# AdaLN transformer block: causal RoPE attention and a thresholded mixture of experts

A Trainium2 kernel in Tile, and a series of changes to it. Each change is traced through the code, then its result is given.

A `setup` stage computes the modulation vectors with matmuls, stores shift and scale in `modT`, and folds the two gates into `woG` and `gb_bc`, while all expert weights are loaded once into `weights`. For each batch, `attention` handles blocks of two 128-row tiles: layer norm, QKV projection, rotary embedding, causal softmax against the growing `kT` and `v`, output projection into `x_t`, second norm and expert gating. `experts` then runs all eight experts over the 256 rows of a block; the loop issues the attention of the next block before the experts of the previous one. TensorE writes `psum`, `psum_h` and `psum_y`; VectorE, ScalarE and GpSimd do the elementwise work, and GpSimd touches only SBUF. The framework orders accesses by each tile's recorded reads and writes, and a slot of a tag passes to its next tile only after every access to the earlier tile.

## The reference

~~~python
import numpy as np
import jax
import jax.numpy as jnp
def _softmax(x, axis=-1):
    return jax.nn.softmax(x, axis=axis)
def _gelu(x):
    return jax.nn.gelu(x, approximate=True)
def _silu(x):
    return jax.nn.silu(x)
def _sigmoid(x):
    return jax.nn.sigmoid(x)
def _layernorm(x, axis=-1, eps=1e-05):
    m = jnp.mean(x, axis=axis, keepdims=True)
    v = jnp.var(x, axis=axis, keepdims=True)
    return (x - m) / jnp.sqrt(v + eps)
def _scatter_add(tgt, idx, src, axis=0):
    return tgt.at[idx].add(src)
def _segment_sum(src, seg, n):
    return jax.ops.segment_sum(src, seg, n)
kernel_name = 'mk_adaln_d1_jaxref_r4_1923bd'
def setup_inputs(seed: int=0):
    np.random.seed(seed)
    _w = jnp.asarray
    def _L0_attn_setup():
        import jax, jax.numpy as jnp
        import numpy as np
        D = 256
        HS = 128
        NKV = 2
        def apply_rope(x):
            d = x.shape[-1]
            T = x.shape[-2]
            positions = jnp.arange(0, d, 2, dtype=jnp.float32)
            theta = 10000.0 ** (-2.0 * positions / d)
            angles = jnp.arange(T, dtype=jnp.float32)[:, None] * theta[None, :]
            cos, sin = (jnp.cos(angles), jnp.sin(angles))
            xr = x.reshape(x.shape[:-1] + (d // 2, 2))
            out = jnp.stack([xr[..., 0] * cos - xr[..., 1] * sin, xr[..., 1] * cos + xr[..., 0] * sin], axis=-1)
            return out.reshape(x.shape)
        key = jax.random.key(seed)
        k1, k2, k3, k4, k5 = jax.random.split(key, 5)
        B, T = (4, 512)
        x = jax.random.normal(k1, (B, T, D), dtype=jnp.float32)
        s = 1.0 / np.sqrt(D)
        Wq = jax.random.normal(k2, (NKV, HS, D), dtype=jnp.float32) * s
        Wk = jax.random.normal(k3, (HS, D), dtype=jnp.float32) * s
        Wv = jax.random.normal(k4, (HS, D), dtype=jnp.float32) * s
        Wo = jax.random.normal(k5, (D, NKV * HS), dtype=jnp.float32) * (1.0 / np.sqrt(NKV * HS))
        return {'x': x, 'Wq': Wq, 'Wk': Wk, 'Wv': Wv, 'Wo': Wo}
    _L0_attn_in = _L0_attn_setup()
    def _L0_ffn_setup():
        import jax, jax.numpy as jnp
        import numpy as np
        MAX_THRESHOLD = 0.125
        key = jax.random.key(seed)
        ks = jax.random.split(key, 5)
        B, S, D, FF, E = (2, 512, 256, 1024, 8)
        sd = 1.0 / np.sqrt(D)
        sf = 1.0 / np.sqrt(FF)
        return {'inputs': jax.random.normal(ks[0], (B, S, D), dtype=jnp.float32), 'Wg': jax.random.normal(ks[1], (D, E), dtype=jnp.float32) * sd, 'bg': jnp.zeros((E,), dtype=jnp.float32), 'Wt': jax.random.normal(ks[2], (D, 1), dtype=jnp.float32) * sd, 'bt': jnp.zeros((1,), dtype=jnp.float32), 'W1': jax.random.normal(ks[3], (E, D, FF), dtype=jnp.float32) * sd, 'b1': jnp.zeros((E, FF), dtype=jnp.float32), 'W2': jax.random.normal(ks[4], (E, FF, D), dtype=jnp.float32) * sf, 'b2': jnp.zeros((E, D), dtype=jnp.float32)}
    _L0_ffn_in = _L0_ffn_setup()
    _L0_c = _w((lambda *s: np.random.randn(*s).astype(np.float32) * 0.05)(2, 256))
    _L0_wmod = _w((lambda *s: np.random.randn(*s).astype(np.float32) * 0.05)(256, 6 * 256) * 256 ** (-0.5))
    _d = {'L0_attn_x': _L0_attn_in['x'], 'L0_attn_Wq': _L0_attn_in['Wq'], 'L0_attn_Wk': _L0_attn_in['Wk'], 'L0_attn_Wv': _L0_attn_in['Wv'], 'L0_attn_Wo': _L0_attn_in['Wo'], 'L0_ffn_Wg': _L0_ffn_in['Wg'], 'L0_ffn_bg': _L0_ffn_in['bg'], 'L0_ffn_Wt': _L0_ffn_in['Wt'], 'L0_ffn_bt': _L0_ffn_in['bt'], 'L0_ffn_W1': _L0_ffn_in['W1'], 'L0_ffn_b1': _L0_ffn_in['b1'], 'L0_ffn_W2': _L0_ffn_in['W2'], 'L0_ffn_b2': _L0_ffn_in['b2'], 'L0_c': _L0_c, 'L0_wmod': _L0_wmod}
    _x0 = _d['L0_attn_x']
    _d['L0_attn_x'] = jax.random.normal(jax.random.fold_in(jax.random.key(seed), 1), (2, 2048, 256), dtype=_x0.dtype)
    del _x0
    return _d
def reference(L0_attn_x, L0_attn_Wq, L0_attn_Wk, L0_attn_Wv, L0_attn_Wo, L0_ffn_Wg, L0_ffn_bg, L0_ffn_Wt, L0_ffn_bt, L0_ffn_W1, L0_ffn_b1, L0_ffn_W2, L0_ffn_b2, L0_c, L0_wmod):
    def _L0_attn_ref(x, Wq, Wk, Wv, Wo):
        import jax, jax.numpy as jnp
        import numpy as np
        D = 256
        HS = 128
        NKV = 2
        def apply_rope(x):
            d = x.shape[-1]
            T = x.shape[-2]
            positions = jnp.arange(0, d, 2, dtype=jnp.float32)
            theta = 10000.0 ** (-2.0 * positions / d)
            angles = jnp.arange(T, dtype=jnp.float32)[:, None] * theta[None, :]
            cos, sin = (jnp.cos(angles), jnp.sin(angles))
            xr = x.reshape(x.shape[:-1] + (d // 2, 2))
            out = jnp.stack([xr[..., 0] * cos - xr[..., 1] * sin, xr[..., 1] * cos + xr[..., 0] * sin], axis=-1)
            return out.reshape(x.shape)
        B, T, _ = x.shape
        k = apply_rope(x @ Wk.T)
        v = x @ Wv.T
        q = jnp.einsum('btd,hkd->bhtk', x, Wq)
        q = apply_rope(q)
        scale = HS ** (-0.5)
        scores = jnp.einsum('bhtk,bsk->bhts', q, k) * scale
        causal = jnp.tril(jnp.ones((T, T), dtype=bool))
        scores = jnp.where(causal, scores, -jnp.inf)
        w = jax.nn.softmax(scores, axis=-1)
        out = jnp.einsum('bhts,bsk->bhtk', w, v)
        out = out.transpose(0, 2, 1, 3).reshape(B, T, NKV * HS)
        return out @ Wo.T
    def _L0_ffn_ref(inputs, Wg, bg, Wt, bt, W1, b1, W2, b2):
        import jax, jax.numpy as jnp
        import numpy as np
        MAX_THRESHOLD = 0.125
        x = inputs.reshape(-1, inputs.shape[-1])
        gate = jax.nn.softmax(x @ Wg + bg, axis=-1)
        thr = jax.nn.sigmoid(x @ Wt + bt) * MAX_THRESHOLD
        adapted = gate - thr
        mask = (adapted >= 0).astype(x.dtype)
        w = adapted * mask
        s = jnp.sum(w, axis=-1, keepdims=True)
        s = jnp.where(s == 0, jnp.ones_like(s), s)
        w = w / s
        h = jax.nn.gelu(jnp.einsum('td,edf->etf', x, W1) + b1[:, None, :])
        eo = jnp.einsum('etf,efd->etd', h, W2) + b2[:, None, :]
        out = jnp.einsum('te,etd->td', w, eo)
        return out.reshape(inputs.shape)
    x = L0_attn_x
    mod = (_silu(L0_c) @ L0_wmod).reshape(L0_c.shape[0], 6, 1, -1)
    sa, ca, ga, sb, cb, gb = (mod[:, 0], mod[:, 1], mod[:, 2], mod[:, 3], mod[:, 4], mod[:, 5])
    ga = (2 * (ga >= 0) - 1) * jnp.maximum(jnp.abs(ga), 0.25)
    gb = (2 * (gb >= 0) - 1) * jnp.maximum(jnp.abs(gb), 0.25)
    h = _layernorm(x, axis=-1) * (1 + ca) + sa
    x = x + ga * _L0_attn_ref(h, L0_attn_Wq, L0_attn_Wk, L0_attn_Wv, L0_attn_Wo)
    h = _layernorm(x, axis=-1) * (1 + cb) + sb
    x = x + gb * _L0_ffn_ref(h, L0_ffn_Wg, L0_ffn_bg, L0_ffn_Wt, L0_ffn_bt, L0_ffn_W1, L0_ffn_b1, L0_ffn_W2, L0_ffn_b2)
    return x
~~~

## The kernel

This version passes the check below.

~~~python
from contextlib import ExitStack
import numpy as np
import concourse.bass as bass
import concourse.tile as tile
from concourse import mybir
from concourse.bass import ds, ts
from concourse.masks import make_causal_mask, make_identity
from concourse._compat import with_exitstack
F32 = mybir.dt.float32
AF = mybir.ActivationFunctionType
ALU = mybir.AluOpType
AX = mybir.AxisListType
P = 128
B, T, D = 2, 2048, 256
HS, NH = 128, 2
E, FF = 8, 1024
KD = D // P
NF = FF // P
NT = T // P
TB = 2
NB = NT // TB
SC = 512
EPS = 1e-5
MASKED = -3.0e38
@with_exitstack
def adaln_block_kernel(ctx, tc, x, wqkvT, woT, wgt, bgt, w1, b1T, w2, b2, cT, wmod, rope, out):
    nc = tc.nc
    PSUM = bass.MemoryType.PSUM
    const = ctx.enter_context(tc.tile_pool(name="const", bufs=1))
    wpool = ctx.enter_context(tc.tile_pool(name="weights", bufs=1))
    psum = ctx.enter_context(tc.tile_pool(name="psum", bufs=4, space=PSUM))
    psum_h = ctx.enter_context(tc.tile_pool(name="psum_h", bufs=2, space=PSUM))
    psum_y = ctx.enter_context(tc.tile_pool(name="psum_y", bufs=1, space=PSUM))
    def ps_tile(name):
        return psum.tile([P, 512], F32, tag="ps", name=name)
    ident = const.tile([P, P], F32, name="ident")
    make_identity(nc, ident)
    mask = const.tile([P, P], F32, name="mask")
    make_causal_mask(nc, mask, mask_val=MASKED)
    neg_half = const.tile([P, 1], F32, name="neg_half")
    nc.gpsimd.memset(neg_half, -0.5)
    wqkv_sb = const.tile([P, KD, 4 * HS], F32, name="wqkv_sb")
    wgt_sb = const.tile([P, KD, E + 1], F32, name="wgt_sb")
    bgt_sb = const.tile([P, E + 1], F32, name="bgt_sb")
    b1_sb = const.tile([P, E * NF], F32, name="b1_sb")
    b2_sb = const.tile([E, D], F32, name="b2_sb")
    modT = const.tile([P, 12, B], F32, name="modT")
    gb_bc = const.tile([P, B, D], F32, name="gb_bc")
    woG = const.tile([P, B, NH, D], F32, name="woG")
    with tc.tile_pool(name="setup", bufs=1) as setup:
        c_sb = setup.tile([P, KD, B], F32, name="c_sb")
        nc.sync.dma_start(c_sb, cT.rearrange("(k p) b -> p k b", p=P))
        wmod_sb = setup.tile([P, KD, 6 * D], F32, name="wmod_sb")
        for k in range(KD):
            nc.sync.dma_start(wmod_sb[:, k, :], wmod[k * P : (k + 1) * P, :])
        nc.sync.dma_start(wqkv_sb, wqkvT.rearrange("(k p) f -> p k f", p=P))
        wo_sb = setup.tile([P, NH, D], F32, name="wo_sb")
        nc.sync.dma_start(wo_sb, woT.rearrange("(h p) d -> p h d", p=P))
        nc.sync.dma_start(wgt_sb, wgt.rearrange("(k p) e -> p k e", p=P))
        nc.sync.dma_start(bgt_sb, bgt.partition_broadcast(P))
        nc.sync.dma_start(b1_sb, b1T)
        nc.sync.dma_start(b2_sb, b2)
        sc = setup.tile([P, KD, B], F32, name="sc")
        nc.scalar.activation(sc, c_sb, AF.Silu)
        pm = ps_tile("pm")
        for j in range(12):
            for k in range(KD):
                nc.tensor.matmul(
                    pm[:, j * B : (j + 1) * B],
                    wmod_sb[:, k, j * P : (j + 1) * P],
                    sc[:, k, :],
                    start=(k == 0),
                    stop=(k == KD - 1),
                )
        nc.vector.tensor_copy(modT.rearrange("p j b -> p (j b)"), pm[:, : 12 * B])
        for which in (1, 4):
            nc.vector.tensor_scalar(
                modT[:, KD * which : KD * (which + 1), :],
                modT[:, KD * which : KD * (which + 1), :],
                1.0, None, ALU.add,
            )
        sc_bc = setup.tile([P, KD, B, P], F32, name="sc_bc")
        nc.vector.tensor_copy(sc_bc, sc.unsqueeze(3).to_broadcast([P, KD, B, P]))
        for b in range(B):
            pg = ps_tile(f"pg{b}")
            for g, which in enumerate((2, 5)):
                for k in range(KD):
                    nc.tensor.matmul(
                        pg[:, g * D : (g + 1) * D],
                        sc_bc[:, k, b, :],
                        wmod_sb[:, k, which * D : (which + 1) * D],
                        start=(k == 0),
                        stop=(k == KD - 1),
                    )
            g_sb = setup.tile([P, 2 * D], F32, name=f"g_sb{b}")
            nc.vector.tensor_copy(g_sb, pg)
            sign = setup.tile([P, 2 * D], F32, name=f"sign{b}")
            nc.vector.tensor_scalar(sign, g_sb, 0.0, 2.0, ALU.is_ge, ALU.mult)
            size = setup.tile([P, 2 * D], F32, name=f"size{b}")
            nc.vector.scalar_tensor_tensor(size, g_sb, -1.0, g_sb, ALU.mult, ALU.max)
            nc.vector.tensor_scalar(size, size, 0.25, None, ALU.max)
            ga = setup.tile([P, D], F32, name=f"ga{b}")
            nc.vector.scalar_tensor_tensor(
                ga, sign[:, :D], 1.0, size[:, :D], ALU.subtract, ALU.mult
            )
            nc.vector.scalar_tensor_tensor(
                gb_bc[:, b, :], sign[:, D:], 1.0, size[:, D:], ALU.subtract, ALU.mult
            )
            for h in range(NH):
                nc.vector.tensor_tensor(woG[:, b, h, :], wo_sb[:, h, :], ga, ALU.mult)
    w1_sb, w2_sb = [], []
    for e in range(E):
        w1_e = wpool.tile([P, KD, FF], F32, tag=f"w1_{e}", name=f"w1_{e}")
        w2_e = wpool.tile([P, NF, D], F32, tag=f"w2_{e}", name=f"w2_{e}")
        nc.scalar.dma_start(w1_e, w1[e].rearrange("(k p) f -> p k f", p=P))
        nc.scalar.dma_start(w2_e, w2[e].rearrange("(f p) d -> p f d", p=P))
        w1_sb.append(w1_e)
        w2_sb.append(w2_e)
    kv = ctx.enter_context(tc.tile_pool(name="kv", bufs=1))
    xp = ctx.enter_context(tc.tile_pool(name="xp", bufs=5))
    work = ctx.enter_context(tc.tile_pool(name="work", bufs=2))
    sp = ctx.enter_context(tc.tile_pool(name="sp", bufs=8))
    gp = ctx.enter_context(tc.tile_pool(name="gp", bufs=4))
    small = ctx.enter_context(tc.tile_pool(name="small", bufs=4))
    def normed(x_t, b, scale_at, shift_at, dst, u):
        st = small.tile([P, 6], F32, tag="st", name=f"st{u}")
        nc.vector.bn_stats(st, x_t)
        mv = small.tile([P, 2], F32, tag="mv", name=f"mv{u}")
        nc.vector.bn_aggr(mv, st)
        rstd = small.tile([P, 1], F32, tag="rstd", name=f"rstd{u}")
        nc.gpsimd.tensor_scalar(rstd, mv[:, 1:2], EPS, None, ALU.add)
        nc.gpsimd.tensor_tensor(rstd, rstd, neg_half, ALU.pow)
        xn = work.tile([P, D], F32, tag="xn", name=f"xn{u}")
        nc.vector.tensor_scalar(xn, x_t, mv[:, 0:1], rstd, ALU.subtract, ALU.mult)
        pt = ps_tile(f"pxn{u}")
        for k in range(KD):
            nc.tensor.transpose(pt[:, ts(k, P)], xn[:, ts(k, P)], ident)
        for k in range(KD):
            nc.vector.tensor_scalar(
                dst[:, k, :],
                pt[:, ts(k, P)],
                modT[:, KD * scale_at + k, b : b + 1],
                modT[:, KD * shift_at + k, b : b + 1],
                ALU.mult,
                ALU.add,
            )
    def attention_tile(b, i, kT, v, h2T, t):
        u = f"_{b}_{i}"
        x_t = xp.tile([P, D], F32, tag="x", name=f"x{u}")
        nc.sync.dma_start(x_t, x[b, ts(i, P), :])
        cs = work.tile([P, HS], F32, tag="cs", name=f"cs{u}")
        nc.sync.dma_start(cs, rope[ts(i, P), :])
        hT = work.tile([P, KD, P], F32, tag="hT", name=f"hT{u}", bufs=1)
        normed(x_t, b, 1, 0, hT, f"a{u}")
        pq = ps_tile(f"pq{u}")
        for k in range(KD):
            nc.tensor.matmul(
                pq, hT[:, k, :], wqkv_sb[:, k, :], start=(k == 0), stop=(k == KD - 1)
            )
        nc.scalar.copy(v[:, i, :], pq[:, 3 * HS :])
        pairs = pq[:, : 3 * HS].rearrange("p (h j two) -> p h j two", h=3, two=2)
        cos = cs[:, : HS // 2].unsqueeze(1).to_broadcast([P, 3, HS // 2])
        sin = cs[:, HS // 2 :].unsqueeze(1).to_broadcast([P, 3, HS // 2])
        t1 = work.tile([P, 3, HS // 2, 2], F32, tag="t1", name=f"t1{u}", bufs=1)
        t2 = work.tile([P, 3, HS // 2, 2], F32, tag="t2", name=f"t2{u}", bufs=1)
        for z in range(2):
            nc.vector.tensor_tensor(t1[:, :, :, z], pairs[:, :, :, z], cos, ALU.mult)
            nc.vector.tensor_tensor(t2[:, :, :, z], pairs[:, :, :, 1 - z], sin, ALU.mult)
        nc.gpsimd.tensor_tensor(t1[:, :, :, 0], t1[:, :, :, 0], t2[:, :, :, 0], ALU.subtract)
        nc.gpsimd.tensor_tensor(t1[:, :, :, 1], t1[:, :, :, 1], t2[:, :, :, 1], ALU.add)
        rot = t1.rearrange("p h j two -> p (h j two)")
        pr = ps_tile(f"pr{u}")
        for h in range(3):
            nc.tensor.transpose(pr[:, ts(h, P)], rot[:, ts(h, P)], ident)
        nc.scalar.copy(kT[:, ts(i, P)], pr[:, 2 * P : 3 * P])
        qT = work.tile([P, NH, P], F32, tag="qT", name=f"qT{u}")
        nc.scalar.copy(qT.rearrange("p h t -> p (h t)"), pr[:, : NH * P])
        n = (i + 1) * P
        nch = (n + SC - 1) // SC
        scale = float(HS) ** -0.5
        probs, rden = [], []
        for h in range(NH):
            mx = small.tile([P, 5], F32, tag="mx", name=f"mx{u}_{h}")
            s_h = []
            for c in range(nch):
                w = min(SC, n - c * SC)
                pscore = ps_tile(f"psc{u}_{h}_{c}")
                nc.tensor.matmul(
                    pscore[:, :w], qT[:, h, :], kT[:, ds(c * SC, w)], start=True, stop=True
                )
                s = sp.tile([P, SC], F32, tag="s", name=f"s{u}_{h}_{c}")
                free = w if c < nch - 1 else w - P
                if free:
                    nc.vector.tensor_scalar(
                        s[:, :free], pscore[:, :free], 1.0, None, ALU.mult, ALU.max,
                        accum_out=mx[:, c : c + 1],
                    )
                if c == nch - 1:
                    col = c + 1 if free else c
                    nc.vector.tensor_tensor(s[:, free:w], pscore[:, free:w], mask, ALU.add)
                    nc.vector.reduce_max(mx[:, col : col + 1], s[:, free:w], axis=AX.X)
                s_h.append((s, w))
            nmx = small.tile([P, 1], F32, tag="nmx", name=f"nmx{u}_{h}")
            nc.vector.tensor_reduce(nmx, mx[:, : col + 1], AX.X, ALU.max, negate=True)
            nc.vector.tensor_scalar(nmx, nmx, scale, None, ALU.mult)
            den = small.tile([P, 4], F32, tag="den", name=f"den{u}_{h}")
            for c, (s, w) in enumerate(s_h):
                nc.scalar.activation(
                    s[:, :w], s[:, :w], AF.Exp, bias=nmx, scale=scale,
                    accum_out=den[:, c : c + 1],
                )
            rd = small.tile([P, 1], F32, tag="rd", name=f"rd{u}_{h}")
            nc.vector.reduce_sum(rd, den[:, :nch], axis=AX.X)
            nc.vector.reciprocal(rd, rd)
            probs.append(s_h)
            rden.append(rd)
        pav = ps_tile(f"pav{u}")
        for c0 in range(0, i + 1, 2):
            m = min(2, i + 1 - c0)
            ptr = ps_tile(f"ptr{u}_{c0}").rearrange("p (c h t) -> p c h t", c=2, h=NH)
            for j in range(m):
                for h in range(NH):
                    s = probs[h][(c0 + j) * P // SC][0]
                    nc.tensor.transpose(
                        ptr[:, j, h, :], s[:, ds((c0 + j) * P % SC, P)], ident
                    )
            pT = work.tile([P, 2, NH, P], F32, tag="pT", name=f"pT{u}_{c0}")
            nc.vector.tensor_copy(pT[:, :m], ptr[:, :m])
            for j in range(m):
                nc.tensor.matmul(
                    pav[:, : NH * P],
                    v[:, c0 + j, :],
                    pT[:, j].rearrange("p h t -> p (h t)"),
                    start=(c0 + j == 0),
                    stop=(c0 + j == i),
                )
        aT = work.tile([P, NH, P], F32, tag="aT", name=f"aT{u}", bufs=1)
        nc.scalar.copy(aT.rearrange("p h t -> p (h t)"), pav[:, : NH * P])
        po = ps_tile(f"po{u}")
        for h in range(NH):
            nc.tensor.matmul(
                po[:, ts(h, D)], aT[:, h, :], woG[:, b, h, :], start=True, stop=True
            )
        for h in range(NH):
            nc.vector.scalar_tensor_tensor(
                x_t, po[:, ts(h, D)], rden[h], x_t, ALU.mult, ALU.add
            )
        hT2 = h2T[:, :, ts(t, P)]
        normed(x_t, b, 4, 3, hT2, f"f{u}")
        pl = ps_tile(f"pl{u}")
        for k in range(KD):
            nc.tensor.matmul(
                pl[:, : E + 1], hT2[:, k, :], wgt_sb[:, k, :], start=(k == 0), stop=(k == KD - 1)
            )
        lg = small.tile([P, E + 1], F32, tag="lg", name=f"lg{u}")
        nc.vector.tensor_tensor(lg, pl[:, : E + 1], bgt_sb, ALU.add)
        ngm = small.tile([P, 1], F32, tag="ngm", name=f"ngm{u}")
        nc.vector.tensor_reduce(ngm, lg[:, :E], AX.X, ALU.max, negate=True)
        ge = small.tile([P, E], F32, tag="ge", name=f"ge{u}")
        gs = small.tile([P, 1], F32, tag="gs", name=f"gs{u}")
        nc.scalar.activation(ge, lg[:, :E], AF.Exp, bias=ngm, accum_out=gs)
        thr = small.tile([P, 1], F32, tag="thr", name=f"thr{u}")
        nc.scalar.activation(thr, lg[:, E:], AF.Tanh, scale=0.5)
        nc.vector.tensor_scalar(thr, thr, 0.0625, 0.0625, ALU.mult, ALU.add)
        nc.vector.reciprocal(gs, gs)
        nc.vector.tensor_scalar(ge, ge, gs, thr, ALU.mult, ALU.subtract)
        nc.vector.tensor_scalar(ge, ge, 0.0, None, ALU.max)
        ws = small.tile([P, 1], F32, tag="ws", name=f"ws{u}")
        nc.vector.reduce_sum(ws, ge, axis=AX.X)
        nc.vector.scalar_tensor_tensor(ws, ws, 0.0, ws, ALU.is_equal, ALU.add)
        nc.vector.reciprocal(ws, ws)
        wts = small.tile([P, E], F32, tag="wts", name=f"wts{u}")
        nc.vector.tensor_scalar(wts, ge, ws, None, ALU.mult)
        pw = ps_tile(f"pw{u}")
        nc.tensor.transpose(pw[:E, :P], wts, ident)
        wT = small.tile([E, P], F32, tag="wT", name=f"wT{u}", bufs=2)
        nc.scalar.copy(wT, pw[:E, :P])
        pb = ps_tile(f"pb{u}")
        nc.tensor.matmul(pb[:, :D], wT, b2_sb, start=True, stop=True)
        acc = work.tile([P, D], F32, tag="acc", name=f"acc{u}", bufs=4)
        nc.scalar.copy(acc, pb[:, :D])
        return x_t, wts, acc
    def attention(b, n, kT, v):
        h2T = work.tile([P, KD, TB * P], F32, tag="h2T", name=f"h2T_{b}_{n}")
        return h2T, [attention_tile(b, n * TB + t, kT, v, h2T, t) for t in range(TB)]
    def experts(b, n, h2T, tiles):
        for e in range(E):
            ys = [
                psum_y.tile([P, D], F32, tag=f"y{t}", name=f"y_{b}_{n}_{e}_{t}")
                for t in range(TB)
            ]
            for f in range(NF):
                ph = psum_h.tile([P, TB * P], F32, tag="h", name=f"ph_{b}_{n}_{e}_{f}")
                for k in range(KD):
                    nc.tensor.matmul(
                        ph, w1_sb[e][:, k, ts(f, P)], h2T[:, k, :],
                        start=(k == 0), stop=(k == KD - 1),
                    )
                g = gp.tile([P, TB * P], F32, tag="g", name=f"g_{b}_{n}_{e}_{f}")
                at = e * NF + f
                nc.scalar.activation(
                    g, ph, AF.Gelu_apprx_tanh, bias=b1_sb[:, at : at + 1]
                )
                for t in range(TB):
                    nc.tensor.matmul(
                        ys[t], g[:, ts(t, P)], w2_sb[e][:, f, :],
                        start=(f == 0), stop=(f == NF - 1),
                    )
            for t, (_, wts, acc) in enumerate(tiles):
                nc.vector.scalar_tensor_tensor(
                    acc, ys[t], wts[:, e : e + 1], acc, ALU.mult, ALU.add
                )
        for t, (x_t, _, acc) in enumerate(tiles):
            nc.gpsimd.tensor_tensor(acc, acc, gb_bc[:, b, :], ALU.mult)
            nc.gpsimd.tensor_tensor(x_t, x_t, acc, ALU.add)
            nc.sync.dma_start(out[b, ts(n * TB + t, P), :], x_t)
    ahead = None
    for b in range(B):
        kT = kv.tile([P, T], F32, tag="kT", name=f"kT_{b}")
        v = kv.tile([P, NT, HS], F32, tag="v", name=f"v_{b}")
        for n in range(NB):
            done = (b, n, *attention(b, n, kT, v))
            if ahead is not None:
                experts(*ahead)
            ahead = done
    experts(*ahead)
def _rope_table():
    at = np.arange(0, HS, 2, dtype=np.float32)
    theta = np.float32(10000.0) ** (np.float32(-2.0) * at / np.float32(HS))
    angles = np.arange(T, dtype=np.float32)[:, None] * theta[None, :]
    return np.concatenate([np.cos(angles), np.sin(angles)], axis=1).astype(np.float32)
def kernel(
    L0_attn_x, L0_attn_Wq, L0_attn_Wk, L0_attn_Wv, L0_attn_Wo, L0_ffn_Wg, L0_ffn_bg, L0_ffn_Wt,
    L0_ffn_bt, L0_ffn_W1, L0_ffn_b1, L0_ffn_W2, L0_ffn_b2, L0_c, L0_wmod,
):
    import concourse.bacc as bacc
    from concourse.bass_utils import run_bass_kernel_spmd
    wq = np.asarray(L0_attn_Wq).reshape(NH * HS, D)
    arrays = {
        "x": np.asarray(L0_attn_x),
        "wqkvT": np.concatenate([wq, np.asarray(L0_attn_Wk), np.asarray(L0_attn_Wv)]).T,
        "woT": np.asarray(L0_attn_Wo).T,
        "wgt": np.concatenate([np.asarray(L0_ffn_Wg), np.asarray(L0_ffn_Wt)], axis=1),
        "bgt": np.concatenate([np.asarray(L0_ffn_bg), np.asarray(L0_ffn_bt)]),
        "w1": np.asarray(L0_ffn_W1),
        "b1T": np.asarray(L0_ffn_b1).reshape(E * NF, P).T,
        "w2": np.asarray(L0_ffn_W2),
        "b2": np.asarray(L0_ffn_b2),
        "cT": np.asarray(L0_c).T,
        "wmod": np.asarray(L0_wmod),
        "rope": _rope_table(),
    }
    arrays = {f"in_{name}": np.ascontiguousarray(a) for name, a in arrays.items()}
    nc = bacc.Bacc("TRN2", target_bir_lowering=False, num_devices=1)
    args = [
        nc.dram_tensor(name, a.shape, mybir.dt.from_np(a.dtype), kind="ExternalInput").ap()
        for name, a in arrays.items()
    ]
    args.append(nc.dram_tensor("out_0", (B, T, D), F32, kind="ExternalOutput").ap())
    with tile.TileContext(nc) as tc:
        adaln_block_kernel(tc, *args)
    r = run_bass_kernel_spmd(nc, [arrays], core_ids=[0])
    return r.results[0]["out_0"]
~~~

## The check

Each version is built for the chip and then run in the instruction-level simulator with its race detector on. The run must end, and the outputs must be finite and agree with the reference within bounds. A version can fail by a data race (a PSUM bank conflict among them), a semaphore race, a deadlock, NaN or inf, wrong values, a read of memory that it has not written, or a refusal by the build. The simulator fills memory that was never written with NaN and refuses most reads of bytes that still belong to an earlier tile. Tile gives a tile its slot at its first write; tiles of one tag take their slots in the order in which the code first writes them, while other ready work may be reordered; a deadlock over slots is found when the kernel is built.

## Change 1, to the kernel above

~~~diff
--- before.py
+++ after.py
@@ -63,7 +63,8 @@
         sc = setup.tile([P, KD, B], F32, name="sc")
         nc.scalar.activation(sc, c_sb, AF.Silu)
         pm = ps_tile("pm")
-        for j in range(12):
+        by_feature = [KD * which + k for which in (0, 1, 3, 4) for k in range(KD)]
+        for j in by_feature:
             for k in range(KD):
                 nc.tensor.matmul(
                     pm[:, j * B : (j + 1) * B],
~~~

The change replaces the loop over all twelve column groups of `pm` with a loop over the groups in `by_feature`, built from modulation indices 0, 1, 3 and 4. Two things are to be checked: whether every column in `pm[:, : 12 * B]` is written before `tensor_copy` reads it, and whether `by_feature` covers every `modT` column that `normed` uses.

`by_feature` takes `KD * which + k` for `which` in (0, 1, 3, 4) and `k` in 0 and 1, which gives groups 0 to 3 and 6 to 9. With `B` = 2 the matmuls therefore write `pm` columns 0 to 7 and 12 to 19, sixteen in all. `pm` is the first tile taken from tag `ps`, and no memset or other instruction writes it. The next reader, `nc.vector.tensor_copy(modT.rearrange("p j b -> p (j b)"), pm[:, : 12 * B])`, still spans 24 columns. Groups 4, 5, 10 and 11, which are columns 8 to 11 and 20 to 23, were never written, and the copy reads them.

`normed` is called with `scale_at`, `shift_at` of 1, 0 and of 4, 3. It reads `modT` groups 2, 3, 0, 1 and 8, 9, 6, 7, all of them in `by_feature`, so the second place holds.

The skipped groups belong to the gates, which are computed separately in `pg`. On a chip the copy would carry stale values into `modT` columns that nobody reads, so only the simulator's rule is broken; that rule stops the version at the copy.

Verdict: it reads memory that it has not written, or goes out of bounds.

Result: the version read memory that it had not written, or went out of bounds.

~~~text
RuntimeError: Attempt to read data for psum tensor pm_107 (id: 1) accessed memory that's partially uninitialized
~~~

## Change 2, to the kernel above

~~~diff
--- before.py
+++ after.py
@@ -28,6 +28,9 @@
     PSUM = bass.MemoryType.PSUM
     const = ctx.enter_context(tc.tile_pool(name="const", bufs=1))
     wpool = ctx.enter_context(tc.tile_pool(name="weights", bufs=1))
+    xp = ctx.enter_context(tc.tile_pool(name="xp", bufs=5))
+    work = ctx.enter_context(tc.tile_pool(name="work", bufs=2))
+    small = ctx.enter_context(tc.tile_pool(name="small", bufs=4))
     psum = ctx.enter_context(tc.tile_pool(name="psum", bufs=4, space=PSUM))
     psum_h = ctx.enter_context(tc.tile_pool(name="psum_h", bufs=2, space=PSUM))
     psum_y = ctx.enter_context(tc.tile_pool(name="psum_y", bufs=1, space=PSUM))
@@ -63,7 +66,8 @@
         sc = setup.tile([P, KD, B], F32, name="sc")
         nc.scalar.activation(sc, c_sb, AF.Silu)
         pm = ps_tile("pm")
-        for j in range(12):
+        by_feature = [KD * which + k for which in (0, 1, 3, 4) for k in range(KD)]
+        for j in by_feature:
             for k in range(KD):
                 nc.tensor.matmul(
                     pm[:, j * B : (j + 1) * B],
@@ -72,12 +76,14 @@
                     start=(k == 0),
                     stop=(k == KD - 1),
                 )
-        nc.vector.tensor_copy(modT.rearrange("p j b -> p (j b)"), pm[:, : 12 * B])
-        for which in (1, 4):
+        for which in (0, 1, 3, 4):
+            at = ds(KD * which * B, KD * B)
             nc.vector.tensor_scalar(
-                modT[:, KD * which : KD * (which + 1), :],
-                modT[:, KD * which : KD * (which + 1), :],
-                1.0, None, ALU.add,
+                modT.rearrange("p j b -> p (j b)")[:, at],
+                pm[:, at],
+                1.0 if which in (1, 4) else 0.0,
+                None,
+                ALU.add,
             )
         sc_bc = setup.tile([P, KD, B, P], F32, name="sc_bc")
         nc.vector.tensor_copy(sc_bc, sc.unsqueeze(3).to_broadcast([P, KD, B, P]))
~~~

The change adds earlier openings of `xp`, `work` and `small`, keeps the later ones, and fills `modT` from `pm` by four `tensor_scalar` calls over the groups in `by_feature`. Two things are to be checked: whether the pools opened under both sets of names fit in SBUF, and whether each `at` slice covers only written `pm` columns and all `modT` columns that `normed` reads.

The early `xp`, `work` and `small` are bound before `psum`, and the same three names are bound again after `kv`. Between the two bindings every tile comes from `const`, `wpool`, `setup` or `ps_tile`. Slots exist per tag, and the early pools never receive a tag, so they hold no bytes. `normed` and `attention_tile` run after the rebinding and draw on the later pools. With `setup` closed the sum per partition is 12.5 + 128 + 16 + 5 + 22 + 16 + 4 + 2.9 = 206.4 KiB, below the 208 KiB usable.

`at` is `ds(KD * which * B, KD * B)`, four columns starting at 4 × `which`: 0 to 3, 4 to 7, 12 to 15 and 16 to 19. `by_feature` is [0, 1, 2, 3, 6, 7, 8, 9], and at two columns per group its matmuls write exactly these columns of `pm`. Every read is of written data.

`normed` reads `modT` groups 2, 3 and 8, 9 as scales and 0, 1 and 6, 7 as shifts. All eight are filled; the scales receive 1.0, the shifts 0.0. The gate groups stay unwritten and unread.

Verdict: it passes the check.

Result: the version passed the check.

## Change 3, to the kernel above

~~~diff
--- before.py
+++ after.py
@@ -117,11 +117,11 @@
         w1_sb.append(w1_e)
         w2_sb.append(w2_e)
     kv = ctx.enter_context(tc.tile_pool(name="kv", bufs=1))
-    xp = ctx.enter_context(tc.tile_pool(name="xp", bufs=5))
+    xp = ctx.enter_context(tc.tile_pool(name="xp", bufs=6))
     work = ctx.enter_context(tc.tile_pool(name="work", bufs=2))
     sp = ctx.enter_context(tc.tile_pool(name="sp", bufs=8))
     gp = ctx.enter_context(tc.tile_pool(name="gp", bufs=4))
-    small = ctx.enter_context(tc.tile_pool(name="small", bufs=4))
+    small = ctx.enter_context(tc.tile_pool(name="small", bufs=6))
     def normed(x_t, b, scale_at, shift_at, dst, u):
         st = small.tile([P, 6], F32, tag="st", name=f"st{u}")
         nc.vector.bn_stats(st, x_t)
@@ -161,7 +161,7 @@
         pairs = pq[:, : 3 * HS].rearrange("p (h j two) -> p h j two", h=3, two=2)
         cos = cs[:, : HS // 2].unsqueeze(1).to_broadcast([P, 3, HS // 2])
         sin = cs[:, HS // 2 :].unsqueeze(1).to_broadcast([P, 3, HS // 2])
-        t1 = work.tile([P, 3, HS // 2, 2], F32, tag="t1", name=f"t1{u}", bufs=1)
+        t1 = work.tile([P, 3, HS // 2, 2], F32, tag="t1", name=f"t1{u}")
         t2 = work.tile([P, 3, HS // 2, 2], F32, tag="t2", name=f"t2{u}", bufs=1)
         for z in range(2):
             nc.vector.tensor_tensor(t1[:, :, :, z], pairs[:, :, :, z], cos, ALU.mult)
~~~

The change raises `xp` from five to six buffers and `small` from four to six, and gives `t1` the two buffers of `work`. Two things are to be checked: whether the enlarged pools fit in a partition of SBUF beside `const`, `weights`, `kv`, `sp` and `gp`, and whether `t1` with two slots and `t2` with one still pair correctly within each `attention_tile`.

When `small` is opened, `setup` has closed, and the open SBUF pools are `const`, `weights`, `kv`, `xp`, `work`, `sp` and `gp`. `const` is 12.5 KiB per partition, `weights` 128, `kv` 16, `sp` 16 and `gp` 4. Six `x` slots of 1 KiB make `xp` 6 KiB. One `t1` tile is 384 floats, 1.5 KiB, so a second slot raises `work` from 22 to 23.5 KiB. The sum so far is 206.0 KiB.

`small` has thirteen tags padded to 32 bytes and `lg` at 64, which is 480 bytes per buffer. Six buffers and the two `wT` slots of 512 bytes come to 3904 bytes, 3.8 KiB. The total would be 209.8 KiB, while the Trainium skill's page "SBUF — State Buffer" leaves about 208. `small` is opened last, so it is the pool that finds no room.

As for `t1` and `t2`, each `attention_tile` names its own pair, and the GpSimd instructions wait for the VectorE products they read. The `t2` slot passes on only after both of them, so the pairing holds. The build stops at `small`.

Verdict: the build refuses it.

Result: the version was refused by the build.

~~~text
ValueError: Not enough space for pool "small" with 3.8125 kb per partition, max_allocated=0 in MemoryType.SB. There was 1.8125 kb per partition left
  Pool allocated at kernel.py:124
  line 361, in kernel: adaln_block_kernel(tc, *args)
~~~

## Change 4, to the kernel above

~~~diff
--- before.py
+++ after.py
@@ -117,11 +117,11 @@
         w1_sb.append(w1_e)
         w2_sb.append(w2_e)
     kv = ctx.enter_context(tc.tile_pool(name="kv", bufs=1))
-    xp = ctx.enter_context(tc.tile_pool(name="xp", bufs=5))
+    xp = ctx.enter_context(tc.tile_pool(name="xp", bufs=6))
     work = ctx.enter_context(tc.tile_pool(name="work", bufs=2))
-    sp = ctx.enter_context(tc.tile_pool(name="sp", bufs=8))
+    sp = ctx.enter_context(tc.tile_pool(name="sp", bufs=5))
     gp = ctx.enter_context(tc.tile_pool(name="gp", bufs=4))
-    small = ctx.enter_context(tc.tile_pool(name="small", bufs=4))
+    small = ctx.enter_context(tc.tile_pool(name="small", bufs=6))
     def normed(x_t, b, scale_at, shift_at, dst, u):
         st = small.tile([P, 6], F32, tag="st", name=f"st{u}")
         nc.vector.bn_stats(st, x_t)
@@ -150,7 +150,7 @@
         nc.sync.dma_start(x_t, x[b, ts(i, P), :])
         cs = work.tile([P, HS], F32, tag="cs", name=f"cs{u}")
         nc.sync.dma_start(cs, rope[ts(i, P), :])
-        hT = work.tile([P, KD, P], F32, tag="hT", name=f"hT{u}", bufs=1)
+        hT = work.tile([P, KD, P], F32, tag="hT", name=f"hT{u}")
         normed(x_t, b, 1, 0, hT, f"a{u}")
         pq = ps_tile(f"pq{u}")
         for k in range(KD):
@@ -161,7 +161,7 @@
         pairs = pq[:, : 3 * HS].rearrange("p (h j two) -> p h j two", h=3, two=2)
         cos = cs[:, : HS // 2].unsqueeze(1).to_broadcast([P, 3, HS // 2])
         sin = cs[:, HS // 2 :].unsqueeze(1).to_broadcast([P, 3, HS // 2])
-        t1 = work.tile([P, 3, HS // 2, 2], F32, tag="t1", name=f"t1{u}", bufs=1)
+        t1 = work.tile([P, 3, HS // 2, 2], F32, tag="t1", name=f"t1{u}")
         t2 = work.tile([P, 3, HS // 2, 2], F32, tag="t2", name=f"t2{u}", bufs=1)
         for z in range(2):
             nc.vector.tensor_tensor(t1[:, :, :, z], pairs[:, :, :, z], cos, ALU.mult)
@@ -234,7 +234,7 @@
                     start=(c0 + j == 0),
                     stop=(c0 + j == i),
                 )
-        aT = work.tile([P, NH, P], F32, tag="aT", name=f"aT{u}", bufs=1)
+        aT = work.tile([P, NH, P], F32, tag="aT", name=f"aT{u}")
         nc.scalar.copy(aT.rearrange("p h t -> p (h t)"), pav[:, : NH * P])
         po = ps_tile(f"po{u}")
         for h in range(NH):
~~~

The change cuts `sp` from eight buffers to five, raises `xp` and `small` to six, and gives `hT`, `t1` and `aT` two buffers each. Two things are to be checked: whether the pools together fit in a partition of SBUF, and whether five `sp` slots hold all `s` tiles that `probs` keeps live across both heads at the largest `nch`.

`const`, `weights`, `kv` and `gp` take 12.5 + 128 + 16 + 4 KiB per partition. `xp` is now 6, `sp` 5 × 2 = 10, `work` 22 + 1 + 1.5 + 1 = 25.5 and `small` 3.8 KiB. The sum is 205.8 KiB of 208, so the pools fit.

Each head writes `nch` tiles of tag `s`, and `probs` keeps both heads. Up to `i` = 7 that is at most 4 tiles. At `i` = 8, `n` = 1152 and `nch` = 3, so 6 are needed. Head 0 takes three slots, and head 1 takes two for `c` = 0 and 1. For `c` = 2, `free` is 0, so the first write of its `s` is the mask add, which waits for a sixth slot.

Without that add, `reduce_max`, `nmx` and every `Exp` of head 1 wait. The `ptr` of `c0` = 0 needs head 1's transposes, then come `pT` and the first write of `pav`. Later `ptr` tiles follow `pav` in tag `ps`, yet only they finish the reads of head 0's chunks. Head 1's two tiles await `Exp`. No slot is freed, and the circle is closed.

Verdict: it deadlocks.

Result: the version deadlocked.

~~~text
DeadlockException: Deadlock detected!
Tile cs_0_11_3896 (needed by I-3897, InstDMACopy from kernel.py::152) is waiting for a slot of tag 'cs' of pool 'work' (bufs=2); all of that tag's slots are held by cs_0_10_3705, cs_0_9_3033.
Tile s_0_8_1_2_2924 (needed by I-2925, InstTensorTensor from kernel.py::200) is waiting for a slot of tag 's' of pool 'sp' (bufs=5); all of that tag's slots are held by s_0_8_0_0_2892, s_0_8_0_1_2896, s_0_8_0_2_2900, s_0_8_1_0_2916, s_0_8_1_1_2920.
Tile x_0_14_5483 (needed by I-5484, InstDMACopy from kernel.py::150) is waiting for a slot of tag 'x' of pool 'xp' (bufs=6); all of that tag's slots are held by x_0_10_3703, x_0_11_3894, x_0_12_4575, x_0_13_4783, x_0_8_2851, x_0_9_3031.
If the tiles on a line above must be live at the same time, raise bufs= for their tag or give some of them another tag.
[cut]
~~~

## Change 5, on top of change 2

~~~diff
--- before.py
+++ after.py
@@ -123,11 +123,8 @@
         w1_sb.append(w1_e)
         w2_sb.append(w2_e)
     kv = ctx.enter_context(tc.tile_pool(name="kv", bufs=1))
-    xp = ctx.enter_context(tc.tile_pool(name="xp", bufs=5))
-    work = ctx.enter_context(tc.tile_pool(name="work", bufs=2))
     sp = ctx.enter_context(tc.tile_pool(name="sp", bufs=8))
     gp = ctx.enter_context(tc.tile_pool(name="gp", bufs=4))
-    small = ctx.enter_context(tc.tile_pool(name="small", bufs=4))
     def normed(x_t, b, scale_at, shift_at, dst, u):
         st = small.tile([P, 6], F32, tag="st", name=f"st{u}")
         nc.vector.bn_stats(st, x_t)
~~~

The change removes the later openings of `xp`, `work` and `small`, so their tiles come from the pools opened ahead of `setup`. Two things are to be checked: whether those three pools fit in SBUF with `const`, `weights` and `setup` all live, and whether the reads of `modT` in `normed` wait for the setup writes made through its rearranged view.

While `setup` is open, a partition holds `const` 12.5, `weights` 128, `xp` 5, `work` 22, `small` 2.9 and `setup` at most 30.1 KiB, which is at most 200.5 KiB of the 208 usable. After the `with` block ends, the bytes of `setup` are free for `kv`, `sp` and `gp`, which need 16 + 16 + 4 KiB. The sum is then 206.4 KiB. Reused `setup` bytes pass on only after every access to the tiles that held them.

`x_t`, `xn` and the small statistics share no bytes with `setup`, so early norm work can overlap it, and `modT` must order the rest. The four setup calls write flat columns 0 to 7 and 12 to 19 through `modT.rearrange("p j b -> p (j b)")[:, at]`, a view of the same tile. `normed` reads group `KD * scale_at + k`, column `b`, which is flat column 4 × `scale_at` + 2 × `k` + `b`, and likewise for `shift_at`. With indices 1, 0, 4 and 3 these are the written columns.

Writes and reads meet on the same bytes of one tile, so a read-after-write dependency is recorded and enforced, although both sides run on VectorE.

Verdict: it passes the check.

Result: the version passed the check.

## Change 6, to the kernel above

~~~diff
--- before.py
+++ after.py
@@ -150,7 +150,7 @@
         nc.sync.dma_start(x_t, x[b, ts(i, P), :])
         cs = work.tile([P, HS], F32, tag="cs", name=f"cs{u}")
         nc.sync.dma_start(cs, rope[ts(i, P), :])
-        hT = work.tile([P, KD, P], F32, tag="hT", name=f"hT{u}", bufs=1)
+        hT = work.tile([P, KD, P], F32, tag="hT", name=f"hT{u}")
         normed(x_t, b, 1, 0, hT, f"a{u}")
         pq = ps_tile(f"pq{u}")
         for k in range(KD):
~~~

The change drops `bufs=1` from `hT`, so that it takes the two buffers of `work`. Two things are to be checked: whether the additional `hT` slot fits in a partition of SBUF beside every other pool open at that point, and whether a slot of `hT` is rewritten only after the matmuls into `pq` have read its earlier tile.

One `hT` tile is `KD` × `P` = 256 floats, 1 KiB per partition, so its second slot raises `work` from 22 to 23 KiB. When `small`, the last pool, is opened, `const` holds 12.5, `weights` 128, `kv` 16, `xp` 5, `sp` 16 and `gp` 4 KiB, and `setup` has closed. With `small` at 2944 bytes the sum is 207.4 KiB. The Trainium skill's page "SBUF — State Buffer" gives 224 KiB active less 16 KiB of descriptor scratch, about 208, so the slot fits with less than 1 KiB left.

Each `hT` tile is written by the two `tensor_scalar` calls on `dst[:, k, :]` and read by the two matmuls into `pq`. The framework releases the slot after all four accesses. When the tile of a later attention tile takes that slot, its first `tensor_scalar` waits for the release, so no matmul loses its operand.

Each matmul in turn depends on the write of the `hT[:, k, :]` it reads. The second `normed` call writes a slice of `h2T`, a different tag, and takes nothing from `hT`.

Verdict: it passes the check.

Result: the version passed the check.

## Change 7, to the kernel above

~~~diff
--- before.py
+++ after.py
@@ -234,7 +234,7 @@
                     start=(c0 + j == 0),
                     stop=(c0 + j == i),
                 )
-        aT = work.tile([P, NH, P], F32, tag="aT", name=f"aT{u}", bufs=1)
+        aT = work.tile([P, NH, P], F32, tag="aT", name=f"aT{u}")
         nc.scalar.copy(aT.rearrange("p h t -> p (h t)"), pav[:, : NH * P])
         po = ps_tile(f"po{u}")
         for h in range(NH):
~~~

The change drops `bufs=1` from `aT`, so that it takes the two buffers of `work`. Two things are to be checked: whether a slot of `aT` is rewritten only after the matmuls into `po` have read its earlier tile, and whether the additional slot fits in a partition of SBUF beside every other pool open at that point.

An `aT` tile has one writer, `nc.scalar.copy(aT.rearrange("p h t -> p (h t)"), pav[:, : NH * P])`, which fills all 256 columns. Its readers are the two matmuls into `po`, which use `aT[:, 0, :]` and `aT[:, 1, :]` as stationary operands. The matmuls wait for the ScalarE copy through the recorded read-after-write dependency. The slot is released only after both matmuls, and the copy that reuses it belongs to a later attention tile. That copy waits for the release, so the operands of `po` stay intact.

The extra slot is `NH` × `P` = 256 floats, 1 KiB per partition, so `work` becomes 23 KiB. Beside it stand `const` 12.5, `weights` 128, `kv` 16, `xp` 5, `sp` 16 and `gp` 4 KiB, together 204.5 KiB. `setup` closed before these later pools opened.

`small` is opened last and needs 4 × 480 bytes for its fourteen four-slot tags plus 1024 bytes for `wT`, 2.9 KiB. The total is 207.4 KiB, under the 208 KiB that remain of 224 after the descriptor scratch. Every pool finds its room.

Verdict: it passes the check.

Result: the version passed the check.
